# Stacked graph convolutions over 6250 nodes and 106250 edges

A Trainium2 kernel in raw Bass, and a series of changes to it. Each change is traced through the code, then its result is given.

The fast path runs `STG` = 14 stages, each cut into `NB` = 144 beats of tensor-engine work. Destination tiles 0 to 19 are summed from source rows that the gpsimd engine gathers into `ring_f`, multiplied by one-hot blocks that the vector engine builds three per batch in `hot`. Tiles 20 to 48 are products with dense edge matrices, which scatters fill in DRAM and the sync engine streams into the `SLOTS` = 6 slots of `room`. The 13 groups of `ORDER` then pass through `turned`, `hidden` (kind 2 only) and `mixed` on the tensor engine and `post` on the scalar and vector engines, and `x_of` alternates between `hcur` and `acc`. Counting semaphores such as `unit_used`, `hot_built`, `batch_done`, `z_done`, `po_done` and `x_rdy` order the engines, and `whole` is a general path that walks all edges.

## The inputs

The reference program's inputs, by name, type and shape:

~~~text
x: float32 [6250, 128]
src: int32 [106250]
dst: int32 [106250]
edge_weight: float32 [106250]
L0_gnn_W1l: float32 [128, 128]
L0_gnn_b1l: float32 [128]
L0_gnn_W1r: float32 [128, 128]
L0_gnn_W2l: float32 [128, 128]
L0_gnn_b2l: float32 [128]
L0_gnn_W2r: float32 [128, 128]
L1_gnn_W_conv: float32 [128, 64]
L1_gnn_b_conv: float32 [64]
L1_gnn_W_lin: float32 [64, 128]
L1_gnn_b_lin: float32 [128]
L2_gnn_W1: float32 [128, 128]
L2_gnn_b1: float32 [128]
L2_gnn_W2: float32 [128, 128]
L2_gnn_b2: float32 [128]
L3_gnn_batch_ptr: int32 [11]
L3_gnn_W: float32 [3, 4, 128, 128]
L3_gnn_bias: float32 [3, 128]
L3_gnn_gamma: float32 [3, 128]
L3_gnn_beta: float32 [3, 128]
~~~

## The kernel

This version passes the check below. Parts that the changes do not touch are left out, as marked.

~~~python
import concourse.bass as bass
from concourse import mybir
from contextlib import ExitStack
F32 = mybir.dt.float32
I32 = mybir.dt.int32
ALU = mybir.AluOpType
ACT = mybir.ActivationFunctionType
P = 128
N, D, E = 6250, 128, 106250
D1 = 64
TILES = -(-N // P)
LAST = N - (TILES - 1) * P
CHUNKS = 832
STEPS = CHUNKS + TILES - 1
CG = 7
FULL = E // P
REST = E - FULL * P
NQ = 16
AHEAD = 32
RING = 64
SUB = 8
BATCH = 4
BODY = 16
GT = 7
GROUPS = TILES // GT
PAD_DST = 1 << 20
EPS = 1e-5
HOPS = 3
LAYERS = 3
LINKS = 16
STAGES = 5
assert RING >= AHEAD + 32 and RING >= NQ + TILES - 1 and STEPS % BODY == 0
assert CHUNKS % RING == 0 and TILES % GT == 0
NS = 20
PAIRS = NS // 2
CHP = 36
STP = 39
MIX = 16
QUADS = NS // 4
EDGE0 = 336 * P
LANE = (CHUNKS * P - EDGE0) // P
BIAS = 16
QS = 8
LAP = LANE // QS
RB = 3
RBLOCKS = -(-PAIRS // RB)
DW = [4] * ((TILES - NS) // 4) + [1] * ((TILES - NS) % 4 > 0)
DG = len(DW)
DROWS = DG * P
HOTS = 27
HB = 3
NBATCH = PAIRS * STP // HB
LEAD, TRAIL = 6, 8
GAP = 4
NB = LEAD + NBATCH + TRAIL
MM = (TILES - NS) * TILES
SLOTS = 6
UNIT = 4
ZQ = 4
STG = 14
FH = 5
assert NS % 4 == 0 and (TILES - NS) % 4 <= 1 and LANE % QS == 0 and STP % HB == 0 and HOTS % HB == 0
assert (PAIRS * STP) % HB == 0 and 2 * MIX + 4 == CHP and CHP + 3 == STP
KINDS = [0, 1, 2, 3, 4] + ["hop1", "hop2", "hop3"] * LAYERS
def dense_first(k):
    return NS + 4 * k
def dense_beat(k):
    return -(-sum(DW[:k + 1]) * TILES * NB // MM) - 1
def sparse_beat(q):
    return LEAD + (q + 1) * 2 * STP // HB - 1
def group_order():
    dense = [(dense_beat(k), 0, dense_first(k), DW[k], k) for k in range(DG)]
    sparse = [(sparse_beat(q), 1, 4 * q, 4, q) for q in range(QUADS)]
    return sorted(dense + sparse)
ORDER = group_order()
NG = len(ORDER)
TURN = {(o[1], o[4]): r for r, o in enumerate(ORDER)}
def turn_beats():
    beats = [ORDER[0][0] + 1]
    for o in ORDER[1:]:
        beats.append(max(o[0] + 1, beats[-1] + GAP))
    return beats
TURNS = turn_beats()
def turning(beat):
    return [(a, r) for a in (beat // NB - 1, beat // NB) for r in range(NG) if 0 <= a < STG and a * NB + TURNS[r] == beat]
def last_step(c):
    return c if c < MIX else 2 * c - MIX + 1 if c < MIX + 3 else c + 3
def step_of(i):
    if i < MIX:
        return i, 0, True
    if i < MIX + 6:
        return MIX + (i - MIX) // 2, (i - MIX) % 2, (i - MIX) % 2 == 0
    return i - 3, 1, True
def moved_on(r):
    return min(max(TURNS[r] + 1 - LEAD, 0) + FH, NBATCH + FH)
ROWS = ["L0_gnn_b1l", "L0_gnn_b2l", "L1_gnn_b_lin", "L2_gnn_b1", "L2_gnn_b2"]
SQUARE = ["L0_gnn_W1l", "L0_gnn_W1r", "L0_gnn_W2l", "L0_gnn_W2r"]
def program(nc, A, out):
    ctx = ExitStack()
    with ctx:
        def sb(name, shape, dt=F32):
            return ctx.enter_context(nc.sbuf_tensor(name, shape, dt))
        def pb(name, shape):
            return ctx.enter_context(nc.psum_tensor(name, shape, F32))
        def sem(name):
            return ctx.enter_context(nc.semaphore(name))
        tables = [nc.dram_tensor(f"table{i}", (TILES * P, D), F32, kind="Internal").ap() for i in range(2)]
        table = tables[0]
        dst_pad = nc.dram_tensor("dst_pad", (CG * P, P), F32, kind="Internal").ap()
        wgt_pad = nc.dram_tensor("wgt_pad", (CG * P, P), F32, kind="Internal").ap()
        src_pad = nc.dram_tensor("src_pad", (CG * P, P), F32, kind="Internal").ap()
        counts = nc.dram_tensor("counts", (DROWS, TILES * 512), F32, kind="Internal").ap()
        weights = nc.dram_tensor("weights", (DROWS, TILES * 512), F32, kind="Internal").ap()
        x_kept = nc.dram_tensor("x_kept", (TILES, P, D), F32, kind="Internal").ap().rearrange("t p d -> p t d")
# ... lines 115 to 124 left out
        tabs = ring_f[:, :, :].rearrange("p c d -> p (c d)")
        src_idx = tabs[:, 0:CG * P].bitcast(I32)
        dst_rel = tabs[:, CG * P:2 * CG * P]
        wgt = tabs[:, 2 * CG * P:3 * CG * P]
        slot_row = tabs[0:1, 3 * CG * P:4 * CG * P].bitcast(I32)
        tile_row = tabs[0:1, 4 * CG * P:5 * CG * P].bitcast(I32)
        flag = sb("flag", [1, 4])
        flag_i = sb("flag_i", [1, 4], I32)
        first_dst = sb("first_dst", [1, 1], I32)
        same = sb("same", [P, 1])
        lane_idx = sb("lane_idx", [P, LANE], I32)
        lane_one = sb("lane_one", [P, LANE])
        lane_wgt = sb("lane_wgt", [P, LANE])
        f_src = sb("f_src", [P, PAIRS * CHP], I32)
        f_wgt = sb("f_wgt", [P, PAIRS * CHP])
        f_dst = sb("f_dst", [P, PAIRS, STP])
        begun = sb("begun", [P, NS + 1])
        fits = sb("fits", [1, 4, PAIRS])
        fit = sb("fit", [1, 1])
        spare_i = sb("spare_i", [P, 3], I32)
        spare = sb("spare", [P, 2])
        off_f = sb("off_f", [P, 4, RBLOCKS])
        off_i = sb("off_i", [P, RBLOCKS], I32)
        d2sq = sb("d2sq", [P, TILES])
        room = sb("room", [P, SLOTS, UNIT * 512])
        rflat = room[:, :, :].rearrange("p s n -> p (s n)")
        ring = rflat[:, 0:RING * D].rearrange("p (r d) -> p r d", d=D)
        tb = rflat[:, RING * D:RING * D + GT * D].rearrange("p (t d) -> p t d", d=D)
        t = rflat[:, (RING + GT) * D:(RING + 2 * GT) * D].rearrange("p (t d) -> p t d", d=D)
        stage = sb("stage", [P, RING], I32)
        hot = sb("hot", [P, HOTS, P])
        zz = sb("zz", [P, 4 * GT, D])
        zin = zz[:, 0:2 * GT, :]
        zT = zz[:, 2 * GT:4 * GT, :]
        zflat = zz[:, :, :].rearrange("p t d -> p (t d)")
        z4 = zz[:, 0:4, :]
        zT4 = [zz[:, 4:8, :], zz[:, 8:12, :]]
        hT4 = [zz[:, 12:16, :], zz[:, 16:20, :]]
        t4 = [zz[:, 20:24, :], zz[:, 24:28, :]]
# ... lines 164 to 177 left out
        ones = sb("ones", [P, P])
        iota_i = sb("iota_i", [P, P], I32)
        iota = sb("iota", [P, P])
        ci = sb("ci", [P, CG], I32)
        cf = sb("cf", [P, CG])
        number = sb("number", [P, CG])
        chunk_col = sb("chunk_col", [P, CG])
        chunk_idx = sb("chunk_idx", [P, CG], I32)
        base_col = sb("base_col", [P, CG])
        flat = hcur[:, :, :].rearrange("p t d -> p (t d)")
        ge = flat[:, 0:CG * STEPS].rearrange("p (k s) -> p k s", k=CG)
        oflat = acc[:, :, :].rearrange("p t d -> p (t d)")
        step_f = oflat[:, 0:STEPS]
        step_i = oflat[:, 896:896 + STEPS].bitcast(I32)
        chunk_f = oflat[0:1, 1792:1792 + STEPS]
        chunk_i = oflat[0:1, 2688:2688 + STEPS].bitcast(I32)
        tile_f = oflat[0:1, 3584:3584 + STEPS]
        dnat_i = rflat[:, 0:896].bitcast(I32).rearrange("p (k e) -> p k e", k=CG)
        snat_i = rflat[:, 896:1792].bitcast(I32).rearrange("p (k e) -> p k e", k=CG)
        wnat = rflat[:, 1792:2688].rearrange("p (k e) -> p k e", k=CG)
        dnat = rflat[:, 2688:3584].rearrange("p (k e) -> p k e", k=CG)
# ... lines 199 to 201 left out
        wraw = rflat[:, 6272:6784].rearrange("p (w d) -> p w d", w=4)
        (l_dst, l_dst2, l_src, l_f0, l_f1, l_i0, l_i1, l_i2, l_i3, l_i4) = (
            rflat[:, 6784 + i * LANE:6784 + (i + 1) * LANE] for i in range(10))
        l_di, l_si, l_hi, l_lo, l_acc = (v.bitcast(I32) for v in (l_i0, l_i1, l_i2, l_i3, l_i4))
# ... lines 206 to 214 left out
        def names(text):
            return [sem(n) for n in text.split()]
# ... lines 217 to 242 left out
        DEG = STEPS
# ... lines 244 to 250 left out
            def step(self, a):
                return a * self.steps + (STEP0 + DEG)
            def added(self, a):
                return a * (self.steps + 1) + (ACC0 + DEG + 1)
            def built(self, a):
                return a * (self.steps // BATCH + 2) + (DEG // BATCH + 2)
# ... lines 257 to 265 left out
        def zero(eng, matrix_, zeroed):
            for i in range(7 * DG - 5 if DW[-1] == 1 else 7 * DG):
# ... lines 268 to 273 left out
                else:
                    of = of.rearrange("p (b n) -> p b n", n=512)[:, h * 28:min(h * 28 + 28, TILES), 0:P]
                    eng.dma_start(of, zz[:, 0:min(28, TILES - h * 28), :]).then_inc(zeroed[i % ZQ], 16)
        ZEROS = 7 * DG - (5 if DW[-1] == 1 else 0)
        def wait_zeroed(eng, zeroed):
            for q in range(ZQ):
                eng.wait_ge(zeroed[q], (ZEROS + ZQ - 1 - q) // ZQ * 16)
        def x_of(a):
            return hcur if a % 2 == 0 else acc
        def tiles_v(a):
            return tables[a % 2].rearrange("(t p) d -> p t d", p=P)
        def ln_turn(a, r):
            return [1, 2, 4, 7, 10, 13].index(a) * NG + (r * 2 if a == STG - 1 else r)
        def xo_turn(a, r):
            return [0, 1, 2, 3, 4, 7, 10].index(a) * NG + r
        def unit_turn(a, k, u):
            return (a * DG + k) * NG + u
        def stages(eng, way, stage_of):
            for a in range(STAGES):
# ... lines 293 to 296 left out
        def scale_of(kind):
            return rcnt[:, :] if kind in (0, 1) else dinv[:, 0, :] if kind in (2, 3, 4) else dinv[:, 1, :]
        def uses_h(kind):
            return kind in (0, 1, "hop1")
        block = ctx.enter_context(nc.Block())
        @block.sync
        def _(sp):
# ... lines 304 to 319 left out
            sp.wait_ge(pad_out, 48)
            for to, pad, by in ((l_dst, dst_pad, 0), (l_dst2, dst_pad, LAP), (l_src, src_pad, 0), (lane_wgt[:, :], wgt_pad, 0)):
                flat_pad = pad.rearrange("c e -> (c e)")
                sp.dma_start(to, flat_pad[EDGE0 + by:EDGE0 + by + LANE * P].rearrange("(p t) -> p t", p=P)).then_inc(lanes_in, 16)
            sp.wait_ge(v_x, 1)
            sp.dma_start(hcur[:, 0:TILES - 1, :],
                         A["x"][0:(TILES - 1) * P, :].rearrange("(t p) d -> p t d", p=P)).then_inc(in_h, 16)
            sp.dma_start(hcur[0:LAST, TILES - 1, :], A["x"][(TILES - 1) * P:N, :]).then_inc(in_h, 16)
            def fast():
                wait_zeroed(sp, zeroed_counts)
                zero(sp, weights, zeroed_weights)
                sp.wait_ge(fast_go, 1)
                for a in range(STG):
                    m = weights if a >= STAGES else counts
                    for q in range(QS):
                        if a == 0:
                            sp.wait_ge(scattered[q], LAP * 16)
                        if a == STAGES:
                            sp.wait_ge(scattered[q], LAP * 32)
                    for k in range(DG):
                        of = m[k * P:(k + 1) * P, :].rearrange("p (b n) -> p b n", n=512)
                        for u in range(NG):
                            n = unit_turn(a, k, u)
                            first, nb = ORDER[u][2], ORDER[u][3]
                            if n >= SLOTS:
                                sp.wait_ge(unit_used, n - SLOTS + 1)
                            if a == STG - 1 and k == 0 and u == SLOTS:
                                sp.dma_start(x_of(a + 1)[:, :, :], x_kept).then_inc(f_back, 16)
                            to = room[:, n % SLOTS, 0:nb * DW[k] * P].rearrange("p (b n) -> p b n", b=nb)
                            sp.dma_start(to, of[:, first:first + nb, 0:DW[k] * P]).then_inc(unit_in[n % SLOTS], 16)
                sp.wait_ge(f_out, NG * 16)
            def whole(way):
                sp.wait_ge(in_h, 32)
                sp.wait_ge(in_x, 32)
                sp.dma_start(table_v, xres[:, :, :]).then_inc(x_copied, 16)
                def dense(way, a, kind, layer):
                    rows_in = {0: hcur, 1: acc, 2: acc, 3: acc, "hop1": ring, "hop2": ring}.get(kind)
                    with sp.Fori(0, GROUPS) as g:
                        sp.wait_ge(tb_ready, a * GROUPS + g + 1)
                        sp.sem_inc(sp_go, 1)
                        from_ = tb[:, :, :] if rows_in is None else rows_in[:, bass.ds(g * GT, GT), :]
                        sp.dma_start(table_v[:, bass.ds(g * GT, GT), :], from_).then_inc(table_done, 16)
                        if rows_in is None:
                            sp.wait_ge(table_done, (a * GROUPS + g + 1) * 16)
                            sp.sem_inc(tb_free, 1)
                    if rows_in is not None:
                        sp.wait_ge(table_done, (a + 1) * (GROUPS * 16))
                        sp.sem_inc(tb_free, GROUPS)
                    if kind == 4:
                        sp.dma_start(x_kept, hcur[:, :, :]).then_inc(kept, 16)
                stages(sp, way, dense)
                total = STAGES + LAYERS * HOPS
                sp.wait_ge(tb_ready, total * GROUPS)
                for g in range(GROUPS):
                    sl = slice(g * GT, (g + 1) * GT)
                    sp.dma_start(xres[:, sl, :], x_kept[:, sl, :]).then_inc(back[g], 16)
                for g in range(GROUPS):
                    sp.wait_ge(tb_ready, total * GROUPS + g + 1)
                    lo, hi = g * GT, min((g + 1) * GT, TILES - 1)
                    sp.dma_start(out_v[:, lo:hi, :], acc[:, lo:hi, :]).then_inc(out_done, 16)
                sp.dma_start(out[(TILES - 1) * P:N, :], acc[0:LAST, TILES - 1, :]).then_inc(out_done, 16)
                sp.wait_ge(out_done, (GROUPS + 1) * 16)
            ways(sp, "sp", fast, whole)
        @block.gpsimd
        def _(pool):
            pool.iota(iota_i[:, :], pattern=[[1, P]], base=0, channel_multiplier=0).then_inc(g_const, 1)
            pool.iota(ci[:, :], pattern=[[P, CG]], base=0, channel_multiplier=1).then_inc(g_const, 1)
            pool.iota(step_i, pattern=[[1, STEPS]], base=0, channel_multiplier=0).then_inc(g_const, 1)
            pool.memset(ones[:, :], 1.0).then_inc(g_const, 1)
            pool.memset(ident[:, :], 0.0).then_inc(g_const, 1)
# ... lines 390 to 400 left out
            for k in range(RBLOCKS):
                n = min(RB, PAIRS - k * RB) * CHP
                for w, pad in enumerate((dst_pad, src_pad, wgt_pad)):
                    runs = pad.rearrange("c (e a) -> (c e) a", a=1)
# ... lines 405 to 419 left out
            def fast():
                pool.wait_ge(lanes_ready, 1)
                wait_zeroed(pool, zeroed_counts)
                for i in range(LANE):
                    scatter(0, i)
                wait_zeroed(pool, zeroed_weights)
                pool.wait_ge(fast_go, 1)
                put = 0
                for a in range(STG):
                    rows_from = A["x"] if a == 0 else tables[a % 2]
                    if a:
                        pool.wait_ge(rows_out, a * NG * 16)
                    for c in range(PAIRS * CHP):
                        pair, slot = divmod(c, CHP)
                        if slot % 4 == 0 and a * PAIRS + pair > 0:
                            freed = (a * PAIRS + pair - 1) * STP + last_step(slot + 3)
                            pool.wait_ge(batch_done, freed // HB + 1)
                        pool.indirect_dma_start(out=ring_f[:, slot, :], out_offset=None, in_=rows_from[:, :],
                                                in_offset=bass.IndirectOffsetOnAxis(ap=f_src[:, c:c + 1], axis=0)
                                                ).then_inc(chunk_in[slot], 16)
                        while put < LANE and put * STAGES * PAIRS * CHP < (a * PAIRS * CHP + c + 1) * LANE:
                            scatter(1, put)
                            put += 1
            def whole(way):
                stages(pool, way, gather)
# ... lines 445 to 468 left out
        def _(act):
# ... lines 470 to 485 left out
            def fast():
                act.wait_ge(fast_go, 1)
                wait_zeroed(act, zeroed_weights)
                for a in range(STG):
                    for r in range(NG):
                        post(a, r)
            def post(a, r):
# ... lines 493 to 497 left out
                if dense_:
                    act.wait_ge(unit_used, unit_turn(a, k, NG - 1) + 1)
                else:
                    act.wait_ge(batch_done, a * NBATCH + (k + 1) * 2 * STP // HB)
                if kind in ("hop1", "hop2"):
                    for j in range(w):
# ... lines 504 to 554 left out
                if kind == 4:
                    act.dma_start(x_kept[:, cols, :], xres[:, cols, :]).then_inc(f_kept, 16)
                act.wait_ge(x_rdy, G + 1)
                act.dma_start(tiles_v(a + 1)[:, cols, :], x_to[:, cols, :]).then_inc(rows_out, 16)
            def whole(way):
                stages(act, way, dense)
                with act.Fori(0, GROUPS) as g:
                    root(act, g + (3 + LAYERS) * GROUPS)
# ... lines 563 to 571 left out
                def first_lap(a):
                    for q in range(RING // NQ):
                        quarter(a, 0, q)
# ... lines 575 to 600 left out
                def hidden(g):
                    if kind == 2:
                        act.wait_ge(h64_ps, g + 1)
                        act.sem_inc(act_go, 1)
                        for lo, hi in ((0, 4), (4, 7)):
                            last = act.activation(zT[0:D1, GT + lo:GT + hi, :].rearrange("p t n -> p (t n)"),
                                                  pT[0:D1, lo * P:hi * P], ACT.Relu, bias=bc[:, :])
                        last.then_inc(h64_ready, 1)
# ... lines 609 to 630 left out
            def root(act, n):
                act.wait_ge(var_ready, n + 1)
                act.sem_inc(act_go, 1)
                act.activation(sd[:, :], sd[:, :], ACT.Sqrt).then_inc(sd_ready, 1)
            ways(act, "act", fast, whole)
        @block.tensor
        def _(pe):
# ... lines 638 to 672 left out
            for w in range(3):
                for k in range(RBLOCKS):
                    n = min(RB, PAIRS - k * RB) * CHP
                    last = pe.transpose(pwide[:, w * 512 + k * RB * CHP:w * 512 + k * RB * CHP + n], rows_f[0:n, w, k, :],
                                        ident[0:n, 0:n])
# ... lines 678 to 692 left out
                    pe.wait_ge(acc_done, way.added(a) + it * BODY + (j - (BATCH - 1)))
                if gathers:
                    pe.wait_ge(landed[j % NQ], (a * (way.chunks // NQ) + it + j // NQ + 1) * 16)
                pe.sem_inc(pe_go, 1)
                slot = pe.snap(slots[j], min_val=0, max_val=RING - 1)
                pe.matmul(pstep[j // BATCH % 2][:, j % BATCH * D:(j % BATCH + 1) * D], hot[:, j, :],
                          ring[:, bass.ds(slot, 1), :], start=True, stop=True).then_inc(pe_step, 1)
            def load_slots(it):
                for q in range(0, BODY, 4):
                    pe.load(slots[q:q + 4], slot_row[0:1, bass.ds(it * (BODY) + q, 4)])
            def walk(way, a, gathers, lo, hi):
                with pe.Fori(lo, hi) as it:
                    load_slots(it)
                    for j in range(BODY):
                        step(way, a, it, j, gathers)
            def fast():
                pe.wait_ge(fast_go, 1)
                pe.wait_ge(in_h, 32)
                for beat in range(STG * NB + TURNS[-1] - NB + 4):
                    a, b = divmod(beat, NB)
                    if a < STG:
                        for m in range(b * MM // NB, (b + 1) * MM // NB):
                            sweep(a, m)
                    for g in turning(beat - 2):
                        if KINDS[g[0]] == 2:
                            mixed(*g)
                    for g in turning(beat):
                        turned(*g)
                    for g in turning(beat - 1):
                        if KINDS[g[0]] == 2:
                            hidden(*g)
                        else:
                            mixed(*g)
                    if a < STG and LEAD <= b < LEAD + NBATCH:
                        for n in range(HB):
                            edges(a, b - LEAD, n)
            place = [(u, o - ORDER[u][2]) for u in range(NG) for o in range(ORDER[u][2], ORDER[u][2] + ORDER[u][3])]
            def sweep(a, m):
                k = min(m // (4 * TILES), DG - 1)
                o, j = divmod(m - 4 * TILES * k, DW[k])
                u, blk = place[o]
                w, nb, n = DW[k], ORDER[u][3], unit_turn(a, k, u)
                bank = dense_bank[(a * DG + k) % 2]
                if o == 0 and j == 0 and a * DG + k >= 2:
                    before = divmod(a * DG + k - 2, DG)
                    pe.wait_ge(z_done, before[0] * NG + TURN[0, before[1]] + 1)
                if blk == 0 and j == 0:
                    if k == 0 and a:
                        pe.wait_ge(x_rdy, (a - 1) * NG + u + 1)
                    pe.wait_ge(unit_in[n % SLOTS], (n // SLOTS + 1) * 16)
                end = o == TILES - 1 and j == w - 1
                own = KINDS[a] in (2, 3, 4)
                ins = pe.matmul(bank[:, j * P:(j + 1) * P],
                                room[:, n % SLOTS, (blk * w + j) * P:(blk * w + j + 1) * P],
                                x_of(a)[:, ORDER[u][2] + blk, :], start=o == 0 and j == 0, stop=end and not own)
                if end and own:
                    for i in range(w):
                        ins = pe.matmul(bank[:, i * P:(i + 1) * P], ident[:, :], x_of(a)[:, dense_first(k) + i, :],
                                        start=False, stop=i == w - 1)
                if blk == nb - 1 and j == w - 1:
                    ins.then_inc(unit_used, 1)
            def edges(a, batch, n):
                pair, i = divmod(batch * HB + n, STP)
                c, side, fresh = step_of(i)
                q, tile = pair // 2, 2 * pair + side
                bank = pstep[(a * QUADS + q) % 2]
                begins = pair % 2 == 0 and i == 0
                ends = pair % 2 == 1 and i == STP - 1
                own = KINDS[a] in (2, 3, 4)
                if n == 0:
                    pe.wait_ge(hot_built, a * NBATCH + batch + 1)
                if begins and a * QUADS + q >= 2:
                    before = divmod(a * QUADS + q - 2, QUADS)
                    pe.wait_ge(z_done, before[0] * NG + TURN[1, before[1]] + 1)
                if fresh:
                    pe.wait_ge(chunk_in[c], (a * PAIRS + pair + 1) * 16)
                ins = pe.matmul(bank[:, tile % 4 * P:(tile % 4 + 1) * P], hot[:, (a * PAIRS * STP + batch * HB + n) % HOTS, :],
                                ring_f[:, c, :], start=begins, stop=ends and not own)
                if ends and own:
                    for j in range(4):
                        ins = pe.matmul(bank[:, j * P:(j + 1) * P], ident[:, :], x_of(a)[:, 4 * q + j, :],
                                        start=False, stop=j == 3)
                if n == HB - 1:
                    ins.then_inc(batch_done, 1)
            def turned(a, r):
                G, first, w = a * NG + r, ORDER[r][2], ORDER[r][3]
                pe.wait_ge(z_done, G + 1)
                for j in range(w):
                    ins = pe.transpose(t_bank[0][:, j * P:(j + 1) * P], z4[:, j, :], ident[:, :])
                if uses_h(KINDS[a]):
                    h = xres if KINDS[a] == "hop1" else x_of(a)
                    for j in range(w):
                        ins = pe.transpose(t_bank[1][:, j * P:(j + 1) * P], h[:, first + j, :], ident[:, :])
                ins.then_inc(f_zt_ps, 1)
            def hidden(a, r):
                G, w = a * NG + r, ORDER[r][3]
                pe.wait_ge(f_zt_done, G + 1)
                pe.matmul(t_bank[1][0:D1, 0:w * P], wc[:, :], zT4[G % 2][:, 0:w, :].rearrange("p t d -> p (t d)"),
                          start=True, stop=True).then_inc(f_h_ps, 1)
            def mixed(a, r):
                G, w, kind = a * NG + r, ORDER[r][3], KINDS[a]
                layer = (a - STAGES) // HOPS
                pe.wait_ge(f_zt_done, G + 1)
                if kind == 2:
                    pe.wait_ge(f_h_done, r + 1)
                if G >= 2:
                    pe.wait_ge(po_done, G - 1)
                for j in range(w):
                    o = o_bank[G % 2][:, j * P:(j + 1) * P]
                    z, h = zT4[G % 2][:, j, :], hT4[G % 2][:, j, :]
                    if kind in (0, 1):
                        pe.matmul(o, z, w0[:, 2 * kind, :], start=True, stop=False)
                        ins = pe.matmul(o, h, w0[:, 2 * kind + 1, :], start=False, stop=True)
                    elif kind == 2:
                        ins = pe.matmul(o, hT4[G % 2][0:D1, j, :], wlin[:, :], start=True, stop=True)
                    elif kind in (3, 4):
                        ins = pe.matmul(o, z, w2[:, kind - 3, :], start=True, stop=True)
                    else:
                        k, of = int(kind[3]), layer * (HOPS + 1)
                        if k == 1:
                            pe.matmul(o, h, w3[:, of, :], start=True, stop=False)
                        ins = pe.matmul(o, z, w3[:, of + k, :], start=k != 1, stop=True)
                ins.then_inc(lin_done, 1)
            def dense(way, a, kind, layer):
                walk(way, a, True, 0, CHUNKS // NQ)
                walk(way, a, False, CHUNKS // NQ, STEPS // NQ)
                n = 2 * GT if uses_h(kind) else GT
                with pe.Fori(0, GROUPS) as g:
                    pe.wait_ge(z_ready, a * GROUPS + g + 1)
                    pe.sem_inc(pe_go, 1)
                    for j in range(n):
                        last = pe.transpose(pT[:, j * P:(j + 1) * P], zin[:, j, :], ident[:, :])
                    last.then_inc(zt_ps, 1)
                    pe.wait_ge(zt_ready, a * GROUPS + g + 1)
                    pe.wait_ge(post_done, a * GROUPS + g + 1)
                    pe.sem_inc(pe_go, 1)
                    if kind == 2:
                        zf = zT[:, 0:GT, :].rearrange("p t n -> p (t n)")
                        for lo, hi in ((0, 512), (512, GT * P)):
                            last = pe.matmul(pT[0:D1, lo:hi], wc[:, :], zf[:, lo:hi], start=True, stop=True)
                        last.then_inc(h64_ps, 1)
                        pe.wait_ge(h64_ready, g + 1)
                        pe.sem_inc(pe_go, 1)
                    for j in range(GT):
                        o = pO[:, j * P:(j + 1) * P]
                        z, h = zT[:, j, :], zT[:, GT + j, :]
                        if kind in (0, 1):
                            last = pe.matmul(o, z, w0[:, 2 * kind, :], start=True, stop=False)
                            last = pe.matmul(o, h, w0[:, 2 * kind + 1, :], start=False, stop=True)
                        elif kind == 2:
                            last = pe.matmul(o, zT[0:D1, GT + j, :], wlin[:, :], start=True, stop=True)
                        elif kind in (3, 4):
                            last = pe.matmul(o, z, w2[:, kind - 3, :], start=True, stop=True)
                        else:
                            k = int(kind[3])
                            if k == 1:
                                pe.matmul(o, h, w3[:, bass.ds(layer * (HOPS + 1), 1), :], start=True, stop=False)
                            last = pe.matmul(o, z, w3[:, bass.ds(layer * (HOPS + 1) + k, 1), :],
                                             start=(k != 1), stop=True)
                    last.then_inc(o_ps, 1)
            ways(pe, "pe", fast, lambda way: stages(pe, way, dense))
        @block.vector
        def _(dve):
            V = nc.vector
            count = [0]
            def link(ins):
                count[0] += 1
                ins.then_inc(v_chain, 1)
                dve.wait_ge(v_chain, count[0])
# ... lines 862 to 876 left out
            V.tensor_copy(iota[:, :], iota_i[:, :])
            V.tensor_copy(step_f, step_i)
            link(V.tensor_copy(number[:, :], ci[:, :]))
            link(V.tensor_single_scalar(ci[:, :], dnat_i[:, :, 0], 7, ALU.arith_shift_right))
            link(V.tensor_copy(base_col[:, :], ci[:, :]))
            link(V.memset(base_col[0:1, 0:1], 0.0))
            link(V.tensor_scalar(base_col[:, :], base_col[:, :], float(TILES - 1), None, ALU.min))
            link(V.tensor_tensor(cf[:, :], number[:, :], base_col[:, :], ALU.add))
            for k in range(CG):
                last = V.tensor_scalar(ge[:, k, :], step_f, cf[:, k:k + 1], None, ALU.is_ge)
            last.then_inc(p_walk, 1)
            dve.wait_ge(p_tabs, 1)
# ... lines 889 to 895 left out
            V.tensor_copy(chunk_idx[:, :], chunk_col[:, :]).then_inc(v_walk, 1)
            link(V.tensor_tensor(tile_f, step_f[0:1, :], chunk_f, ALU.subtract))
            V.tensor_copy(tile_row[:, 0:STEPS], tile_f)
            link(V.tensor_copy(chunk_i, chunk_f))
            V.tensor_single_scalar(slot_row[:, 0:STEPS], chunk_i, RING - 1, ALU.bitwise_and)
            link(V.memset(hcur[:, TILES - 1, :], 0.0))
            dve.sem_inc(v_x, 1)
            V.memset(begun[:, 0:1], 0.0)
            for n in range(1, NS + 1):
                link(V.tensor_scalar(below, dnat[:, 0:3, :].rearrange("p k e -> p (k e)"), float(n * P), None, ALU.is_lt))
                link(V.reduce_sum(begun[:, n:n + 1], below, axis=mybir.AxisListType.X))
            dve.sem_inc(v_begun, 1)
            dve.wait_ge(lanes_in, 80)
            link(V.tensor_scalar(l_f0, l_dst, float(N), None, ALU.is_lt))
            link(V.tensor_tensor(l_dst2, l_dst, l_dst2, ALU.is_equal))
            link(V.tensor_tensor(l_dst2, l_dst2, l_f0, ALU.mult))
            V.reduce_sum(same[:, :], l_dst2, axis=mybir.AxisListType.X).then_inc(v_same, 1)
            dve.wait_ge(v_same, 1)
            link(V.tensor_scalar(l_f1, l_dst, float(NS * P), None, ALU.is_ge))
            link(V.tensor_tensor(lane_one[:, :], l_f0, l_f1, ALU.mult))
            link(V.tensor_tensor(lane_wgt[:, :], lane_wgt[:, :], lane_one[:, :], ALU.mult))
            link(V.tensor_copy(spare_i[:, 0:1], number[:, 0:1]))
            link(V.tensor_single_scalar(spare_i[:, 1:2], spare_i[:, 0:1], 3, ALU.arith_shift_right))
            link(V.tensor_single_scalar(spare_i[:, 2:3], spare_i[:, 0:1], 7, ALU.bitwise_and))
            link(V.tensor_copy(spare[:, :], spare_i[:, 1:3]))
            link(V.tensor_scalar(spare[:, 0:1], spare[:, 0:1], float(N), None, ALU.add))
            link(V.tensor_scalar(spare[:, 1:2], spare[:, 1:2], 256.0, None, ALU.mult))
            link(V.tensor_single_scalar(l_lo, step_i[:, 0:LANE], 255, ALU.bitwise_and))
            link(V.tensor_copy(l_f1, l_lo))
            link(V.tensor_scalar(l_f1, l_f1, spare[:, 1:2], None, ALU.add))
            link(V.tensor_scalar(l_dst, l_dst, float(-NS * P), None, ALU.add))
            link(V.tensor_tensor(l_dst, l_dst, l_f1, ALU.subtract))
            link(V.tensor_tensor(l_dst, l_dst, lane_one[:, :], ALU.mult))
            link(V.tensor_tensor(l_dst, l_dst, l_f1, ALU.add))
            link(V.tensor_scalar(l_src, l_src, spare[:, 0:1], None, ALU.subtract))
            link(V.tensor_tensor(l_src, l_src, lane_one[:, :], ALU.mult))
            link(V.tensor_scalar(l_src, l_src, spare[:, 0:1], None, ALU.add))
            link(V.tensor_copy(l_di, l_dst))
            link(V.tensor_copy(l_si, l_src))
            link(V.tensor_single_scalar(l_hi, l_di, 9, ALU.arith_shift_right))
            link(V.tensor_copy(l_f0, l_hi))
            link(V.tensor_single_scalar(l_lo, l_si, P - 1, ALU.bitwise_and))
            link(V.tensor_copy(l_f1, l_lo))
            link(V.tensor_single_scalar(l_hi, l_si, 7, ALU.arith_shift_right))
            link(V.tensor_copy(l_dst2, l_hi))
            link(V.tensor_scalar(l_f0, l_f0, float(P * TILES), None, ALU.mult))
            link(V.tensor_scalar(l_f1, l_f1, float(TILES), None, ALU.mult))
            link(V.tensor_tensor(l_f0, l_f0, l_f1, ALU.add))
            link(V.tensor_tensor(l_f0, l_f0, l_dst2, ALU.add))
            link(V.tensor_copy(l_acc, l_f0))
            link(V.tensor_single_scalar(l_hi, l_acc, 9, ALU.logical_shift_left))
            link(V.tensor_single_scalar(l_lo, l_di, 511, ALU.bitwise_and))
            link(V.tensor_tensor(lane_idx[:, :], l_hi, l_lo, ALU.add))
            dve.sem_inc(lanes_ready, 1)
            dve.wait_ge(p_flag, 1)
            link(V.tensor_copy(begun[:, :], pstep[1][:, 2:3 + NS]))
            lo, mid, hi = begun[0:1, 0:NS:2], begun[0:1, 1:NS:2], begun[0:1, 2:NS + 1:2]
            link(V.tensor_tensor(fits[:, 0, :], mid, lo, ALU.subtract))
            link(V.tensor_tensor(fits[:, 1, :], hi, lo, ALU.subtract))
            link(V.tensor_scalar(fits[:, 2, :], fits[:, 0, :], float(MIX * P), None, ALU.is_ge))
            link(V.tensor_scalar(fits[:, 3, :], fits[:, 0, :], float((MIX + 3) * P), None, ALU.is_le))
            link(V.tensor_tensor(fits[:, 2, :], fits[:, 2, :], fits[:, 3, :], ALU.mult))
            link(V.tensor_scalar(fits[:, 3, :], fits[:, 1, :], float(CHP * P), None, ALU.is_le))
            link(V.tensor_tensor(fits[:, 2, :], fits[:, 2, :], fits[:, 3, :], ALU.mult))
            link(V.reduce_sum(fit[:, :], fits[:, 2, :], axis=mybir.AxisListType.X))
            link(V.tensor_scalar(off_f[:, 0, 0:1], number[:, 0:1], float(CHP), None, ALU.is_ge))
            link(V.tensor_scalar(off_f[:, 0, 1:2], number[:, 0:1], float(2 * CHP), None, ALU.is_ge))
            link(V.tensor_tensor(off_f[:, 0, 2:3], off_f[:, 0, 0:1], off_f[:, 0, 1:2], ALU.add))
            link(V.tensor_scalar(off_f[:, 0, 2:3], off_f[:, 0, 2:3], float(-CHP), None, ALU.mult))
            link(V.tensor_tensor(off_f[:, 0, 2:3], off_f[:, 0, 2:3], number[:, 0:1], ALU.add))
            link(V.tensor_scalar(off_f[:, 0, 2:3], off_f[:, 0, 2:3], float(P), None, ALU.mult))
            for k in range(RBLOCKS):
                at = [begun[:, min(2 * RB * k + 2 * i, NS):min(2 * RB * k + 2 * i, NS) + 1] for i in range(3)]
                link(V.tensor_tensor(off_f[:, 1, k:k + 1], at[1], at[0], ALU.subtract))
                link(V.tensor_tensor(off_f[:, 2, k:k + 1], at[2], at[1], ALU.subtract))
                link(V.tensor_tensor(off_f[:, 1, k:k + 1], off_f[:, 1, k:k + 1], off_f[:, 0, 0:1], ALU.mult))
                link(V.tensor_tensor(off_f[:, 2, k:k + 1], off_f[:, 2, k:k + 1], off_f[:, 0, 1:2], ALU.mult))
# ... lines 973 to 977 left out
            link(V.tensor_copy(flag[:, 0:1], first_dst[:, :]))
            link(V.tensor_scalar(flag[:, 1:2], flag[:, 0:1], float(NS * P), None, ALU.is_lt))
            link(V.tensor_scalar(flag[:, 2:3], fit[:, :], PAIRS - 0.5, None, ALU.is_ge))
            link(V.tensor_scalar(flag[:, 3:4], pstep[1][0:1, 0:1], 0.5, None, ALU.is_lt))
# ... lines 982 to 985 left out
            dve.sem_inc(v_flag, 1)
            link(V.tensor_tensor(base_col[:, :], number[:, :], chunk_col[:, :], ALU.subtract))
            link(V.tensor_scalar(base_col[:, :], base_col[:, :], float(P), None, ALU.mult))
            dve.wait_ge(walk_dma, 16 * 2 * CG)
            for k in range(CG):
# ... lines 991 to 1056 left out
            def wide(col):
                return col.broadcast_to([P, GT, D])
            def column(x):
                return x.rearrange("p (t a) -> p t a", a=1)
# ... lines 1061 to 1063 left out
            def then(ins):
                fast_count[0] += 1
                ins.then_inc(f_chain, 1)
                dve.wait_ge(f_chain, fast_count[0])
            def fast():
                dve.sem_inc(fast_go, 1)
                for n in range(STG * NBATCH + FH + 1):
                    a, batch = divmod(n, NBATCH)
                    if a < STG:
                        if n >= HOTS // HB:
                            dve.wait_ge(batch_done, n - HOTS // HB + 1)
                        for i in range(HB):
                            ins = one_hot(a, batch * HB + i)
                        ins.then_inc(hot_built, 1)
                    for before in (a - 1, a):
                        for r in range(NG):
                            if 0 <= before < STG and before * NBATCH + moved_on(r) == n:
                                post(before, r)
# ... lines 1082 to 1089 left out
            def post(a, r):
# ... lines 1091 to 1095 left out
                if G >= 2:
                    dve.wait_ge(x_rdy, min(G - 1, (STG - 1) * NG))
                if kind in (1, 2, 4, "hop2"):
                    row = rows3[:, 0, layer:layer + 1, :] if kind == "hop2" else rows[:, kind:kind + 1, :]
# ... lines 1100 to 1106 left out
                if kind == "hop1" and layer == 0:
                    dve.wait_ge(f_kept, NG * 16)
                if kind in ("hop1", "hop2"):
                    V.tensor_tensor(xo, po, xo, ALU.add).then_inc(po_done, 1)
# ... lines 1111 to 1135 left out
                then(ins)
                dve.wait_ge(f_back, 16)
                x3 = x_of(a + 1)
                then(V.tensor_tensor(tt, xo, x3[:, sl, :], ALU.add))
# ... lines 1140 to 1155 left out
            def whole(way):
                stages(dve, way, dense)
                final()
            def dense(way, a, kind, layer):
# ... lines 1160 to 1175 left out
                def tile(g, j):
                    return bass.ds(g * GT + j, 1)
                def tiles_of(g):
                    return bass.ds(g * GT, GT)
# ... lines 1180 to 1184 left out
                def finished(g):
                    G = a * GROUPS + g
# ... lines 1187 to 1200 left out
                    elif kind in (0, 3):
                        chained(V.tensor_tensor(t[:, :, :], po, rows[:, kind:kind + 1, :].broadcast_to([P, GT, D]), ALU.add))
                        dve.sem_inc(post_done, 1)
                        if kind == 0:
                            V.tensor_scalar(hcur[:, sl, :], t[:, :, :], 0.0, None, ALU.max).then_inc(tb_ready, 1)
                        else:
                            for j in range(GT):
# ... lines 1208 to 1277 left out
            def final():
                total = STAGES + LAYERS * HOPS
                for g in range(GROUPS):
                    G = g + total * GROUPS
# ... lines 1282 to 1293 left out
_INS = ["x", "src", "dst", "edge_weight", "L0_gnn_W1l", "L0_gnn_b1l", "L0_gnn_W1r", "L0_gnn_W2l", "L0_gnn_b2l",
        "L0_gnn_W2r", "L1_gnn_W_conv", "L1_gnn_b_conv", "L1_gnn_W_lin", "L1_gnn_b_lin", "L2_gnn_W1", "L2_gnn_b1",
        "L2_gnn_W2", "L2_gnn_b2", "L3_gnn_W", "L3_gnn_bias", "L3_gnn_gamma", "L3_gnn_beta"]
def kernel(**inputs):
# ... lines 1298 to 1302 left out
    for name in _INS:
        a = np.ascontiguousarray(inputs[name])
        arrays[f"in_{name}"] = a
        A[name] = nc.dram_tensor(f"in_{name}", a.shape, mybir.dt.from_np(a.dtype), kind="ExternalInput").ap()
    out = nc.dram_tensor("out", (N, D), F32, kind="ExternalOutput").ap()
# ... lines 1308 to 1311 left out
~~~

## The check

Each version is built for the chip and then run in the instruction-level simulator with its race detector on. The run must end, and the outputs must be finite and agree with the reference within bounds. A version can fail by a data race (a PSUM bank conflict among them), a semaphore race, a deadlock, NaN or inf, wrong values, a read of memory that it has not written, or a refusal by the build. The simulator fills memory that was never written with NaN and refuses most reads of bytes that still belong to an earlier tile.

## Change 1, to the kernel above

~~~diff
--- before.py
+++ after.py
@@ -92,7 +92,7 @@
         return MIX + (i - MIX) // 2, (i - MIX) % 2, (i - MIX) % 2 == 0
     return i - 3, 1, True
 def moved_on(r):
-    return min(max(TURNS[r] + 1 - LEAD, 0) + FH, NBATCH + FH)
+    return min(max(ORDER[r][0] + 2 - LEAD, 0) + FH, NBATCH + FH)
 ROWS = ["L0_gnn_b1l", "L0_gnn_b2l", "L1_gnn_b_lin", "L2_gnn_b1", "L2_gnn_b2"]
 SQUARE = ["L0_gnn_W1l", "L0_gnn_W1r", "L0_gnn_W2l", "L0_gnn_W2r"]
 def program(nc, A, out):
~~~

`moved_on(r)` now derives the vector engine's batch for `post` from the group's finishing beat `ORDER[r][0]` instead of its spaced turn `TURNS[r]`. Two things are to be checked: whether the vector engine has built every `hot` batch the tensor engine needs to reach that group's `mixed` before `post` waits for it, and whether groups still reach `post` in `ORDER` sequence.

`ORDER` finishes its 13 groups at beats 19, 31, 39, 57, 59, 79, 83, 99, 109, 119, 135, 139 and 143. `TURNS` is one beat later for each, except at r = 4, where `GAP` turns 60 into 62. The edited line therefore moves only that `post`, from batch 62 to batch 60. The tensor engine still calls `turned` for it at beat 62 and `mixed` at beat 63, or 64 for kind 2. Before that `mixed` it has run `edges` through beat 63 at most, batch 57, which needs `hot_built` at a * 130 + 58. The vector loop builds batch 60 before calling `post` in the same trip, so the count is a * 130 + 61. The `po_done` wait of G - 1 reaches only to r = 2, posted at batch 40.

The new placements are 20, 32, 40, 58, 60, 80, 84, 100, 110, 120 and three times 135. They never decrease, and ties follow `for r in range(NG)`. Batch 135 is trip 5 of the next stage, ahead of that stage's 20. The final one, 13 * 130 + 135 = 1825, lies inside the 1826 trips, so every group is posted in sequence.

Verdict: it passes the check.

Result: the version passed the check.

## Change 2, to the kernel above

This one passes the check and is taken as given; a later change starts from it.

~~~diff
--- before.py
+++ after.py
@@ -349,7 +349,6 @@
                             sp.dma_start(to, of[:, first:first + nb, 0:DW[k] * P]).then_inc(unit_in[n % SLOTS], 16)
                 sp.wait_ge(f_out, NG * 16)
             def whole(way):
-                sp.wait_ge(in_h, 32)
                 sp.wait_ge(in_x, 32)
                 sp.dma_start(table_v, xres[:, :, :]).then_inc(x_copied, 16)
                 def dense(way, a, kind, layer):
~~~

## Change 3, on top of change 2

~~~diff
--- before.py
+++ after.py
@@ -42,6 +42,7 @@
 BIAS = 16
 QS = 8
 LAP = LANE // QS
+PAD_SRC = N + 10
 RB = 3
 RBLOCKS = -(-PAIRS // RB)
 DW = [4] * ((TILES - NS) // 4) + [1] * ((TILES - NS) % 4 > 0)
@@ -141,8 +142,6 @@
         begun = sb("begun", [P, NS + 1])
         fits = sb("fits", [1, 4, PAIRS])
         fit = sb("fit", [1, 1])
-        spare_i = sb("spare_i", [P, 3], I32)
-        spare = sb("spare", [P, 2])
         off_f = sb("off_f", [P, 4, RBLOCKS])
         off_i = sb("off_i", [P, RBLOCKS], I32)
         d2sq = sb("d2sq", [P, TILES])
@@ -913,22 +912,13 @@
             link(V.tensor_scalar(l_f1, l_dst, float(NS * P), None, ALU.is_ge))
             link(V.tensor_tensor(lane_one[:, :], l_f0, l_f1, ALU.mult))
             link(V.tensor_tensor(lane_wgt[:, :], lane_wgt[:, :], lane_one[:, :], ALU.mult))
-            link(V.tensor_copy(spare_i[:, 0:1], number[:, 0:1]))
-            link(V.tensor_single_scalar(spare_i[:, 1:2], spare_i[:, 0:1], 3, ALU.arith_shift_right))
-            link(V.tensor_single_scalar(spare_i[:, 2:3], spare_i[:, 0:1], 7, ALU.bitwise_and))
-            link(V.tensor_copy(spare[:, :], spare_i[:, 1:3]))
-            link(V.tensor_scalar(spare[:, 0:1], spare[:, 0:1], float(N), None, ALU.add))
-            link(V.tensor_scalar(spare[:, 1:2], spare[:, 1:2], 256.0, None, ALU.mult))
-            link(V.tensor_single_scalar(l_lo, step_i[:, 0:LANE], 255, ALU.bitwise_and))
-            link(V.tensor_copy(l_f1, l_lo))
-            link(V.tensor_scalar(l_f1, l_f1, spare[:, 1:2], None, ALU.add))
             link(V.tensor_scalar(l_dst, l_dst, float(-NS * P), None, ALU.add))
-            link(V.tensor_tensor(l_dst, l_dst, l_f1, ALU.subtract))
+            link(V.tensor_tensor(l_dst, l_dst, step_f[:, 0:LANE], ALU.subtract))
             link(V.tensor_tensor(l_dst, l_dst, lane_one[:, :], ALU.mult))
-            link(V.tensor_tensor(l_dst, l_dst, l_f1, ALU.add))
-            link(V.tensor_scalar(l_src, l_src, spare[:, 0:1], None, ALU.subtract))
+            link(V.tensor_tensor(l_dst, l_dst, step_f[:, 0:LANE], ALU.add))
+            link(V.tensor_scalar(l_src, l_src, float(-PAD_SRC), None, ALU.add))
             link(V.tensor_tensor(l_src, l_src, lane_one[:, :], ALU.mult))
-            link(V.tensor_scalar(l_src, l_src, spare[:, 0:1], None, ALU.add))
+            link(V.tensor_scalar(l_src, l_src, float(PAD_SRC), None, ALU.add))
             link(V.tensor_copy(l_di, l_dst))
             link(V.tensor_copy(l_si, l_src))
             link(V.tensor_single_scalar(l_hi, l_di, 9, ALU.arith_shift_right))
~~~

Masked edges now take source row `PAD_SRC` and column `step_f` in place of the per-partition addresses built from `spare`. Two things are to be checked: whether lanes of one scatter that share a `lane_idx` value write only zeros to a cell no real edge uses, and whether `step_f` in `acc` still holds the step numbers when the lane arithmetic reads it.

A masked lane has `lane_one` = 0, and `lane_wgt` is multiplied by it, so both values are zero. Multiplying by `lane_one` and adding back leaves source 6260 and the step number, which `iota` with `channel_multiplier=0` makes equal on every partition. In column i the index is (116 * 49 + 48) * 512 + i, since 6260 is row 116 of tile 48. All masked lanes of a column name one cell, and i <= 495 keeps columns apart. The Trainium skill's DMA page wants indices unique within one DMA and says that of repeated scatter indices one write lands; each here carries zero, which settles the values only. Real sources lie below 6250, so tile 48 uses rows 0 to 105 only, and no real edge owns the cell.

`step_f` is columns 0 to 879 of `acc`, filled on all partitions by `V.tensor_copy(step_f, step_i)`; `step_i` starts at 896 and `chunk_f` at 1792. The `tile_f` subtraction still reads it shortly before the lanes. The lane lines write `room` views, `same`, `lane_one`, `lane_wgt` and `lane_idx`. Stage 0's output reaches `acc` in `post` on the scalar engine, after `fast_go`, which is raised later on the same vector queue. The step numbers are intact.

Verdict: it passes the check.

Result: the version passed the check.

## Change 4, on top of change 3

~~~diff
--- before.py
+++ after.py
@@ -142,6 +142,8 @@
         begun = sb("begun", [P, NS + 1])
         fits = sb("fits", [1, 4, PAIRS])
         fit = sb("fit", [1, 1])
+        spare_i = sb("spare_i", [P, 3], I32)
+        spare = sb("spare", [P, 2])
         off_f = sb("off_f", [P, 4, RBLOCKS])
         off_i = sb("off_i", [P, RBLOCKS], I32)
         d2sq = sb("d2sq", [P, TILES])
@@ -342,10 +344,11 @@
                             first, nb = ORDER[u][2], ORDER[u][3]
                             if n >= SLOTS:
                                 sp.wait_ge(unit_used, n - SLOTS + 1)
-                            if a == STG - 1 and k == 0 and u == SLOTS:
-                                sp.dma_start(x_of(a + 1)[:, :, :], x_kept).then_inc(f_back, 16)
                             to = room[:, n % SLOTS, 0:nb * DW[k] * P].rearrange("p (b n) -> p b n", b=nb)
                             sp.dma_start(to, of[:, first:first + nb, 0:DW[k] * P]).then_inc(unit_in[n % SLOTS], 16)
+                    if a == STG - 1:
+                        sp.wait_ge(unit_used, unit_turn(a, 1, 0))
+                        sp.dma_start(x_of(a + 1)[:, :, :], x_kept).then_inc(f_back, 16)
                 sp.wait_ge(f_out, NG * 16)
             def whole(way):
                 sp.wait_ge(in_x, 32)
~~~

The change redeclares `spare_i` and `spare`, and moves the last stage's `x_kept` load after its unit loads, behind a `unit_used` wait. Two things are to be checked: whether all readers of `x_of(STG)` have finished when that load overwrites it, and whether `f_back` can reach 16 without tensor-engine progress that needs the vector engine past its `f_back` wait.

`x_of(14)` is `hcur`, the input of stage 12; stage 13 sweeps `acc`. The new wait, `unit_turn(13, 1, 0)` = 1365, covers all 13 units of stage 13's k = 0. The Trainium skill's tensor page has matmuls complete in program order, so stage 12's sweeps of `hcur` are over. `spare_i` and `spare` only take space.

The load now follows the loop over k, so the sync engine must first issue all 104 units of stage 13, the last behind `unit_used` >= 1450. On the vector engine `moved_on(0)` is 20: trip 13 * 130 + 20 = 1710 builds batch 20, bringing `hot_built` to 1711, then `post(13, 0)` stops at `dve.wait_ge(f_back, 16)`.

The tensor engine reaches beat 27 of stage 13. Its sweeps there end at m = 275, which is five units into k = 1, so `unit_used` is 1370. Then `edges` for batch 21 needs `hot_built` at 1712, which only the stopped vector engine supplies. The sync engine, six slots ahead, needs a 1371st `unit_used` for unit 1376 and never issues the `f_back` load. The circle is closed.

Verdict: it deadlocks.

Result: the version deadlocked.

~~~text
DeadlockException: Deadlock detected!
simulate(): machine quiescent with 18 timeline(s) still parked — deadlock:
  core 0 I-23940: parked on SemWait { wait: SyncWait { sync_type: semaphore, id: 231, ant_name: Some("batch_done"), wait_mode: sem_ge_imm, wait_value: Some(1712), wait_reg: None }, receive_overhead_ns: 8 }
  core 0 I-2949: parked on SemWait { wait: SyncWait { sync_type: semaphore, id: 229, ant_name: Some("unit_used"), wait_mode: sem_ge_imm, wait_value: Some(1371), wait_reg: None }, receive_overhead_ns: 0 }
  core 0 I-29579: parked on SemWait { wait: SyncWait { sync_type: semaphore, id: 241, ant_name: Some("f_var"), wait_mode: sem_ge_imm, wait_value: Some(67), wait_reg: None }, receive_overhead_ns: 8 }
[cut]
~~~
